# A change to a kernel

A Trainium2 kernel in raw Bass. Each change is traced through the code before it is run; then its result is given, and at the end why.

## The inputs

From the reference program:

~~~python
kernel_name = 'mk_gnn_preln_d2_gnn_r8_dc8ca7'
~~~

The reference program's inputs, by name, type and shape:

~~~text
x: float32 [1250, 768]
src: int32 [20000]
dst: int32 [20000]
edge_type_34: int32 [20000]
L0_gnn_W1: float32 [1024, 768]
L0_gnn_att_src1: float32 [8, 128]
L0_gnn_att_dst1: float32 [8, 128]
L0_gnn_b1: float32 [1024]
L0_gnn_W2: float32 [768, 1024]
L0_gnn_att_src2: float32 [1, 768]
L0_gnn_att_dst2: float32 [1, 768]
L0_gnn_b2: float32 [768]
L1_gnn_W_rel: float32 [34, 768, 768]
L1_gnn_W_root: float32 [768, 768]
L1_gnn_b_rgcn: float32 [768]
L1_gnn_W_gcn: float32 [768, 768]
L1_gnn_b_gcn: float32 [768]
~~~

## The kernel

This version passes the check below. Parts that the changes do not touch are left out, as marked.

~~~python
import concourse.bass as bass
from concourse import mybir
from contextlib import ExitStack
import math
P = 128
NODES = 1250
DIM = 768
EDGES = 20000
HEADS, HEAD_DIM = 8, 128
RELATIONS = 34
NEG_SLOPE = 0.2
SOFTMAX_EPS = 1e-16
# ... lines 13 to 15 left out
NT = -(-NODES // P)
LAST = NODES - (NT - 1) * P
NP = NT * P
KD = DIM // P
HID = HEADS * HEAD_DIM
KH = HID // P
HCOLS = HEAD_DIM + 1
EP, EC = 125, EDGES // 125
REL_TILES = (EDGES - RELATIONS) // P + 1 + RELATIONS
REL_TILES += REL_TILES % 2
REL_ROOM = REL_TILES + NT
RING_E = 12
FIRST = 48
GT = 4
GROUPS = (EDGES - NT) // (GT * P) + 1 + NT
GROUPS += -GROUPS % 4
GROUPS_MIN = -(-EDGES // (GT * P))
HEAVY, HEAVY_ROOM = 4096.0, 8
assert EDGES < HEAVY * HEAVY_ROOM and NT * HEAVY_ROOM <= P
WALK = 16
WALKS = GROUPS * GT // WALK
S_SECOND, W_SECOND, W_PAIRS = 5, 0, 4
DST_TILES = GROUPS * GT
F_SRC, F_DLOC, F_REL, F_DREL, FIELDS = 0, 1, 2, 3, 4
TABLE_COLS = -(-REL_TILES // P)
CC = NP + RELATIONS
def gnn_kernel(nc, x, src, dst, etype, W1, as1, ad1, b1, W2, as2, ad2, b2,
               Wrel, Wroot, brg, Wgcn, bgcn, out):
    f32, bf16, i32, i16 = mybir.dt.float32, mybir.dt.bfloat16, mybir.dt.int32, mybir.dt.int16
    f32r = mybir.dt.float32r
    ALU, ACT, AX = mybir.AluOpType, mybir.ActivationFunctionType, mybir.AxisListType
    ds = bass.ds
    def dram(name, shape, dt=f32):
        return nc.dram_tensor(name, shape, dt, kind="Internal").ap()
    slot_table = dram("slot_table", (NP * RELATIONS, 1), i32)
    uv_rows = dram("uv_rows", (2 * HEADS * NT, P))
    m_rows = dram("m_rows", (2 * HEADS * NT, P))
    m2_rows = dram("m2_rows", (2 * NT, P))
    inv_count = dram("inv_count", (NP * RELATIONS, 1))
# ... lines 55 to 60 stand in the diff
        return v.rearrange("(o n) -> o n", o=1).to_broadcast([P, n])
    begins = {}
    top = ExitStack()
    with top:
        def holder(stack):
            def sb(name, shape, dt=f32):
                tensor = stack.enter_context(nc.sbuf_tensor(name, shape, dt))
                begins[name] = nc.sbuf_base - math.prod(shape[1:]) * (2 if dt in (bf16, i16) else 4)
                return tensor
# ... lines 70 to 73 left out
        def over(name, home, at, shape, dt=f32r):
            return nc.alloc_sbuf_tensor_at(name, shape, dt, offset=begins[home] + 4 * at)
        PS = top.enter_context(nc.psum_tensor("PS", [P, 8, 512], f32))
        PSf = PS[:, :, :].rearrange("p b n -> p (b n)")
        def banks(b, n):
            return PSf[:, b * 512:b * 512 + n]
        iota = keep("iota", [P, P])
        iota16 = keep("iota16", [P, NP], i16)
        pidx = keep("pidx", [P, 1])
# ... lines 83 to 90 left out
        rtab = keep("rtab", [P, REL_ROOM])
        rtab_i = rtab[:, :].bitcast(i32)
# ... lines 93 to 96 left out
        weight_at = keep("weight_at", [P, DST_TILES], i32)
# ... lines 98 to 101 left out
        n_groups = keep("n_groups", [1, 1], i32)
        group_tile = keep("group_tile", [1, GROUPS + 1], i32)
        weight = keep("weight", [P, DST_TILES])
# ... lines 105 to 108 left out
        x2 = region_x[:, :].rearrange("p (j i) -> p j i", i=DIM)
# ... lines 110 to 113 left out
        acc = region_h[:, 0:NT * DIM].rearrange("p (j c) -> p j c", c=DIM)
        s_chain, links = sem("dve_chain"), [0]
        def chain(dve):
            def link(ins):
                links[0] += 1
                ins.then_inc(s_chain, 1)
                dve.wait_ge(s_chain, links[0])
# ... lines 121 to 128 left out
        s_moved, moves = sem("sync_dma_done"), [0]
        def all_moved(sp, n):
            moves[0] += n
            sp.wait_ge(s_moved, 16 * moves[0])
        s_sld = [sem(f"slots_gathered{u}") for u in range(2)]
        s_wload = [sem(f"weights_gathered{u}") for u in range(2)]
        def walk(pool, groups, chunks, table, index, result, done):
            for c in chunks:
                with pool.If(groups > c * (WALK // GT)):
                    if c >= 2:
                        pool.wait_ge(done[c % 2], c // 2 * (16 * WALK))
                    for t in range(c * WALK, (c + 1) * WALK):
                        pool.indirect_dma_start(result[:, t:t + 1], None, table,
                                                bass.IndirectOffsetOnAxis(index[:, t:t + 1], 0)).then_inc(done[c % 2], 16)
        def walk_done(pool, groups, done):
            chunks = pool.snap((groups + (WALK // GT - 1)) // (WALK // GT))
            pool.wait_ge(done[0], pool.snap((chunks + 1) // 2 * (16 * WALK)))
            pool.sem_inc(s_go, 1)
            pool.wait_ge(done[1], pool.snap(chunks // 2 * (16 * WALK)))
            pool.sem_inc(s_go, 1)
# ... lines 149 to 170 left out
        def split_project_pe(pe, pj, source, input_ready, xhi, xlo, whi, wlo):
            def turn(j):
                pe.wait_ge(input_ready[0], input_ready[1](j))
                if j:
                    pe.wait_ge(pj.moved, j)
                for k in range(pj.k):
                    last = nc.tensor.transpose(banks(0, 1024)[:, k * P:(k + 1) * P],
                                               source(j)[:, k * P:(k + 1) * P], ident[:, :])
                last.then_inc(pj.turned, 1)
            turn(0)
            for j in range(NT):
# ... lines 182 to 186 left out
                for k in range(pj.k):
                    for n, (x_, w_) in enumerate(((xhi, whi), (xhi, wlo), (xlo, whi))):
                        at = 0
# ... lines 190 to 206 left out
        CT = holder(counts_life)("CT", [P, NT, NP])
        region_p = holder(counts_life)("region_p", [P, NT * NP])
# ... lines 209 to 213 left out
        with ExitStack() as st:
# ... lines 215 to 238 left out
            before = sb("before", [P, NT])
# ... lines 240 to 269 left out
            UV = ((0, 512), (512, 512), (1024, NP - 1024))
# ... lines 271 to 278 left out
                def _(sp):
                    for n, v in enumerate((src, dst, etype)):
                        sp.dma_start(ids[:EP, n, :], v.rearrange("(p c) -> p c", c=EC)).then_inc(s_ids, 16)
                    sp.dma_start(w1, W1.rearrange("(h c) i -> c h i", c=P)).then_inc(s_w1, 16)
                    sp.dma_start(x_sb[:, 0:NT - 1, :], x[0:(NT - 1) * P, :].rearrange("(j p) i -> p j i", p=P)).then_inc(s_x, 16)
                    sp.wait_ge(s_pad, 1)
                    sp.dma_start(x_sb[:LAST, NT - 1, :], x[(NT - 1) * P:NODES, :]).then_inc(s_x, 16)
                    with nc.allow_non_contiguous_dma(reason="attention vectors as columns"):
                        sp.dma_start(att2[:, :, 0], as2.rearrange("o (k p) -> p (o k)", p=P)).then_inc(s_p2, 16)
                        sp.dma_start(att2[:, :, 1], ad2.rearrange("o (k p) -> p (o k)", p=P)).then_inc(s_p2, 16)
                    sp.wait_ge(s_foldd, 1)
                    sp.dma_start(w2_early, W2.rearrange("(o p) c -> p o c", p=P)).then_inc(s_w2r, 16)
                    sp.wait_ge(s_uvr, 3)
                    sp.dma_start(uv_rows.rearrange("(r j) p -> r (j p)", j=NT), uvT).then_inc(s_moved, 16)
                    all_moved(sp, 1)
                @block.gpsimd
                def _(pool):
                    pool.memset(attc[:, :, :].rearrange("p h c -> p (h c)"), 0.0).then_inc(s_attz, 1)
                    pool.memset(x_sb[:, NT - 1, :], 0.0).then_inc(s_pad, 1)
                    pool.iota(iota16[:, :], [[1, NP]], base=0, channel_multiplier=0).then_inc(s_const, 1)
                    pool.iota(iota[:, :], [[1, P]], base=0, channel_multiplier=0,
                              allow_small_or_imprecise_dtypes=True).then_inc(s_const, 1)
                    pool.iota(pidx[:, :], [[1, 1]], base=0, channel_multiplier=1,
                              allow_small_or_imprecise_dtypes=True).then_inc(s_const, 1)
                    pool.wait_ge(s_attz, 1)
                    diagonal = attc[:, :, :].rearrange("p h c -> p (h c)")
                    with nc.allow_non_contiguous_dma(reason="attention vectors as columns"):
                        pool.dma_start(diagonal[:, 0::2 * HEADS + 2], as1.rearrange("h c -> c h")).then_inc(s_att, 16)
                        pool.dma_start(diagonal[:, 1::2 * HEADS + 2], ad1.rearrange("h c -> c h")).then_inc(s_att, 16)
# ... lines 308 to 312 left out
                    def move(j):
                        act.wait_ge(s_t0, j + 1)
                        nc.scalar.copy(h0T[:, j, :, :].rearrange("p k n -> p (k n)"),
                                       banks(2 * (j % 2), KD * P)).then_inc(s_m0, 1)
# ... lines 317 to 456 left out
                    def turn(j):
                        pe.wait_ge(s_h0, j + 1)
                        if j >= 2:
                            pe.wait_ge(s_m0, j - 1)
                        for k in range(KD):
                            last = nc.tensor.transpose(banks(2 * (j % 2), 1024)[:, k * P:(k + 1) * P],
                                                       x_sb[:, j, k * P:(k + 1) * P], ident[:, :])
                        last.then_inc(s_t0, 1)
# ... lines 465 to 542 left out
        with ExitStack() as st:
            sb = holder(st)
            with ExitStack() as st2:
# ... lines 546 to 559 left out
                with nc.Block() as block:
                    @block.sync
                    def _(sp):
                        sp.wait_ge(s_inv, 1)
                        sp.dma_start(inv_count.rearrange("(j p r) o -> p j (r o)", p=P, r=RELATIONS), inv[:, :, :]).then_inc(s_moved, 16)
                        all_moved(sp, 1)
                    @block.scalar
                    def _(act):
                        groups = act.value_load(n_groups[0:1, 0:1], min_val=0, max_val=GROUPS)
                        with act.Fori(0, GROUPS // 2) as i:
                            with act.If(i * 2 < groups):
                                for g in range(2):
                                    def distances(u):
                                        e = etab[:, ds(i * (2 * GT) + u, 1), :].rearrange("p o f -> p (o f)")
                                        nc.scalar.activation(far_dst[:, u, :], iota[:, :], ACT.Abs,
                                                             bias=e[:, F_DLOC:F_DLOC + 1], scale=-1.0).then_inc(s_far, 1)
# ... lines 576 to 578 left out
                                    for q in range(GT):
# ... lines 580 to 582 left out
                                        nc.scalar.activation(hot_dst[:, g * GT + q, :], far_dst[:, g * GT + q, :], ACT.Relu,
                                                             bias=ones[:, 0:1], scale=-1.0).then_inc(s_hotd, 1)
                        act.wait_ge(s_deg, 1)
                        nc.scalar.activation(deg[:, :], deg[:, :], ACT.Sqrt).then_inc(s_sqrt, 1)
                        for k in range(NT):
                            act.wait_ge(s_cT, k + 1)
                            nc.scalar.copy(CT[:, k, :], banks(3 * (k % 2), NP)).then_inc(s_cTe, 1)
                    @block.vector
                    def _(dve):
# ... lines 592 to 596 left out
                        groups = dve.value_load(n_groups[0:1, 0:1], min_val=0, max_val=GROUPS)
                        def add(n1, used, added, g):
                            at = dve.value_load(group_tile[0:1, ds(n1, 1)], min_val=0, max_val=NT - 1)
# ... lines 600 to 638 left out
                    def _(pe):
# ... lines 640 to 644 left out
                        groups = pe.value_load(n_groups[0:1, 0:1], min_val=0, max_val=GROUPS)
# ... lines 646 to 674 left out
        with ExitStack() as st:
# ... lines 676 to 690 left out
            hn = [part.rearrange("p (j c) -> p j c", c=HEAD_DIM) for part in (
                region_p[:, UPPER + 4 * NP:UPPER + 5 * NP], region_h[:, HA:HA + NP])]
# ... lines 693 to 696 left out
            s_vm = [sem("vm_row0"), sem("vm_row1")]
            s_sub, s_exp, s_mul, s_mm = (sem(n) for n in ("shifted", "exped", "probs", "head_tile_done"))
# ... lines 699 to 704 stand in the diff
                        sp.dma_start(b1c[:, :], b1.rearrange("(k p) -> p k", p=P)).then_inc(s_b1, 16)
                    mr = m_rows.rearrange("(c h j) p -> h c (j p)", c=2, j=NT)
                    halves = m_rows.rearrange("(c f r) p -> f r c p", c=2, f=2)
                    def store_maxima(f):
                        sp.wait_ge(s_rows, f + 1)
                        sp.dma_start(halves[f:f + 1].rearrange("o r c p -> (o r) c p"), m_sb[:, f, :, :]).then_inc(s_moved, 16)
                        all_moved(sp, 1)
# ... lines 712 to 729 left out
                def _(act):
# ... lines 731 to 746 left out
                    def ready(h):
                        act.wait_ge(s_ht, h + 1)
                        nc.scalar.activation(hA[:, :, h, 0:HEAD_DIM], banks(4 * (h % 2), NP).rearrange("p (j c) -> p j c", j=NT),
                                             ACT.Relu, bias=b1c[:, h:h + 1]).then_inc(s_h1, 1)
                    act.wait_ge(s_b1, 16)
                    for h in range(HEADS):
                        for k in range(NT):
                            act.wait_ge(s_sub, h * NT + k + 1)
                            nc.scalar.activation(tt[:, k % SLOTS, 0:NODES], tt[:, k % SLOTS, 0:NODES], ACT.Exp,
                                                 bias=u_neg[:, h, k:k + 1]).then_inc(s_exp, 1)
# ... lines 757 to 763 left out
                def _(dve):
# ... lines 765 to 770 left out
                    def maxima(f):
# ... lines 772 to 779 left out
                        v.scalar_tensor_tensor(shifted[:, 1, hs, :], vd, NEG_SLOPE, mz, ALU.mult, ALU.subtract).then_inc(s_M, 1)
# ... lines 781 to 799 left out
                    for h in range(HEADS):
# ... lines 801 to 810 left out
                        for k in range(NT):
# ... lines 812 to 814 left out
                            v.scalar_tensor_tensor(tt[:, k % SLOTS, 0:NODES], tt[:, k % SLOTS, 0:NODES], BIG, CT[:, k, 0:NODES],
                                                   ALU.min, ALU.mult).then_inc(s_mul, 1)
# ... lines 817 to 820 left out
                def _(pe):
# ... lines 822 to 868 left out
        with ExitStack() as st:
# ... lines 870 to 910 left out
            with nc.Block() as block:
                @block.gpsimd
                def _(pool):
                    groups = pool.value_load(n_groups[0:1, 0:1], min_val=GROUPS_MIN, max_val=GROUPS)
                    pool.wait_ge(s_slots, 16)
                    walk(pool, groups, range(S_SECOND), slot_table, slot_at, slot_of, s_sld)
                @block.sync
                def _(sp):
                    for k in range(KH):
                        sp.dma_start(w2[:, k, :, :], W2[:, k * P:(k + 1) * P].rearrange("(o p) c -> p o c", p=P)).then_inc(s_w2, 16)
                    sp.wait_ge(s_tables, 1)
                    sp.dma_start(slot_table.rearrange("(j p r) o -> p j (r o)", p=P, r=RELATIONS),
                                 pairi[:, 0, :, :]).then_inc(s_slots, 16)
                    fill = msg_dram.rearrange("(t p) o -> t p o", p=P)
                    used = sp.value_load(n_rel_tiles[0:1, 0:1], min_val=1, max_val=REL_TILES)
                    with sp.Fori(0, REL_TILES // 2) as i:
                        with sp.If(i * 2 >= used):
                            for u in range(2):
                                sp.dma_start(fill[ds(i * 2 + u, 1), :, :].rearrange("o p n -> (o p) n"),
                                             CT[:, 0, 0:DIM]).then_inc(s_fill, 16)
                        with sp.If(i * 2 < used):
                            sp.sem_inc(s_fill, 32)
# ... lines 933 to 963 left out
                def _(dve):
# ... lines 965 to 1033 left out
                    v.scalar_tensor_tensor(shifted2[:, 1, :], uv2[:, 1, :], NEG_SLOPE, Mz2[:, :],
                                           ALU.mult, ALU.subtract).then_inc(s_M2, 1)
                    def relations(j):
                        return range(j * RQ, min(RELATIONS, (j + 1) * RQ))
                    def one_hots(j):
# ... lines 1039 to 1042 left out
                        if n:
# ... lines 1044 to 1047 left out
                            v.tensor_tensor(tile_src[:, 0:n, :, :], hot.to_broadcast([P, n, NN, 2]),
                                            src_parts[:, :, :].unsqueeze(1).to_broadcast([P, n, NN, 2]), ALU.mult).then_inc(s_hp, 1)
                    def sources(j):
                        at = [dve.value_load(rel_base[0:1, r:r + 1], min_val=0, max_val=REL_TILES - 1) for r in relations(j)]
# ... lines 1052 to 1066 left out
                def _(pe):
# ... lines 1068 to 1071 left out
                    pieces = [(k, at, w) for k in range(KH) for at, w in spans]
# ... lines 1073 to 1133 left out
        with ExitStack() as st:
# ... lines 1135 to 1139 left out
            work = [(region_p if home == "region_p" else region_h)[:, at:at + 512] for home, at in homes]
            plo = [over(f"plo{u}", home, at, [P, 512]) for u, (home, at) in enumerate(homes)]
            phi = [over(f"phi{u}", home, at + 512, [P, 512]) for u, (home, at) in enumerate(homes)]
            BATCH = ((0, 4), (4, 3), (7, 3))
            UNITS = NT * len(BATCH)
# ... lines 1145 to 1148 left out
            EDGES_AT, ROOT_LAST, PARTS_FROM = 1536, 2304, 3328
            root_lo = over("root_lo", "CT", 0, [P, KD - 1, NP])
            root_hi = over("root_hi", "CT", (KD - 1) * NP, [P, KD - 1, NP])
            root_lo5 = over("root_lo5", "region_h", REST + 2048, [P, DIM])
            root_hi5 = over("root_hi5", "region_p", ROOT_LAST, [P, DIM])
            root_parts = [(CT[:, k, 0:DIM], root_hi[:, k, 0:DIM], root_lo[:, k, 0:DIM]) for k in range(KD - 1)]
            root_parts.append((b2row, root_hi5[:, :], root_lo5[:, :]))
            own = sb("own", [P, 2, KD, P], f32r)
            shared = over("shared", "region_p", 0, [P, 2, KD, P])
# ... lines 1158 to 1166 stand in the diff
                return wparts[:, slot, at:at + n * DIM].rearrange("p o n -> p (o n)")
            wraw = region_h[:, NT * DIM:NT * DIM + KD * DIM].rearrange("p (k o) -> p k o", k=KD)
            gx = [over("edges", "present", 0, [P, DIM], f32)[:, :], region_p[:, EDGES_AT:EDGES_AT + DIM]]
            mo = CT[:, :, :].rearrange("p k d -> p (k d)")[:, 0:2 * DIM].rearrange("p (u c) -> p u c", c=DIM)
            TURNED, PRODUCT = (6, 0), (4, 2)
# ... lines 1172 to 1174 left out
            s_wr = [sem(f"wroot_in{n}") for n in range(KD // 2)]
            wroot = Wroot.rearrange("(k p) o -> p k o", p=P)
            s_tn, s_tm, s_tl, s_mt, s_mo, s_whi, s_wlo = (sem(n) for n in (
                "edges_turned", "edges_hi", "edges_lo", "messages_done", "messages_moved",
                "wrel_hi", "wrel_lo"))
            s_gx = [sem(f"edges_in{u}") for u in range(2)]
            s_ms = [sem(f"messages_stored{u}") for u in range(2)]
            TL = REL_TILES
# ... lines 1183 to 1187 left out
            rstd2 = sb("rstd2", [P, NT])
            nmr2 = sb("nmr2", [P, NT])
            s_x2, s_vh, s_sub2, s_exp2, s_mul2, s_ph, s_pl, s_used2, s_tile2, s_tk2 = (sem(n) for n in (
                "x_again", "values_high", "shifted2", "exped2", "probs2", "probs_high", "probs_split", "unit_used", "tile_done2",
                "tile_taken2"))
            s_mvb, s_lnb, s_hb = (sem(n) for n in ("ln2_stats", "ln2_scale", "h_ready"))
            s_hs = [sem("h_stored0"), sem("h_stored1")]
# ... lines 1195 to 1197 left out
            def finished(n):
                if n >= NT and n % NT == 1:
                    first, count = BATCH[n // NT - 1]
                    return range(first, first + count)
                return ()
            MEASURE, ROOT, ROWS = {}, {}, {}
            for b, (first, count) in enumerate(BATCH[:-1]):
                free = NT * (b + 1) + 1
                ROOT[free + count + 1] = b
                for q in range(count):
                    MEASURE[free + 1 + q] = first + q
                    ROWS[free + count + 2 + q] = first + q, b
            def tiles_of(b):
                return slice(BATCH[b][0], sum(BATCH[b]))
            def order(b):
                return FREE_ORDER if b == len(BATCH) - 1 else range(BATCH[b][1])
            FIRST_TURN, FIRST_MOVE, FIRST_REST = 2 * NT - 2, 2 * NT, 2 * NT + 1
            ROOT_HIGH = {UNITS - 5: (0,), UNITS - 4: (1,), UNITS - 3: (2,), UNITS - 2: (3,), UNITS - 1: (4, 5)}
            ROOT_LOW = {UNITS - 3: 0, UNITS - 2: 1, UNITS - 1: 2}
            with nc.Block() as block:
# ... lines 1218 to 1225 stand in the diff
                    sp.wait_ge(s_pad, 2)
                    sp.dma_start(x2[:, 0:NT - 1, :], x[0:(NT - 1) * P, :].rearrange("(j p) i -> p j i", p=P)).then_inc(s_x2, 16)
# ... lines 1228 to 1233 stand in the diff
                    sp.wait_ge(s_tn, 3)
                    sp.wait_ge(s_mul2, 2 * NT)
                    sp.dma_start(CT[:, 0:2, 0:DIM], wroot[:, 0:2, :]).then_inc(s_wr[0], 16)
                    sp.dma_start(CT[:, 2:4, 0:DIM], wroot[:, 2:4, :]).then_inc(s_wr[1], 16)
                    sp.dma_start(CT[:, 4, 0:DIM], wroot[:, 4, :]).then_inc(s_wr[2], 16)
                    sp.dma_start(b2row, wroot[:, KD - 1, :]).then_inc(s_wr[2], 16)
# ... lines 1240 to 1252 stand in the diff
                        sp.dma_start(wraw[:, :, :], wv[:, ds(r, 1), :, :].rearrange("p o k n -> p (o k) n")).then_inc(s_w, 16)
                    sp.wait_ge(s_w, 16 * RELATIONS)
                @block.gpsimd
# ... lines 1256 to 1288 stand in the diff
                        nc.scalar.copy(vhi[:, k, 0:DIM], hB[:, k, 0:DIM]).then_inc(s_vh, 1)
                    def exponential(n):
                        k, _, w = unit(n)
                        act.wait_ge(s_sub2, n + 1)
                        nc.scalar.activation(work[n % R2][:, 0:w], work[n % R2][:, 0:w], ACT.Exp,
                                             bias=u2n[:, k:k + 1]).then_inc(s_exp2, 1)
# ... lines 1295 to 1298 left out
                    def root(b):
                        act.wait_ge(s_mvb, sum(BATCH[b]))
                        nc.scalar.activation(rstd2[:, tiles_of(b)], mv2[:, tiles_of(b), 1], ACT.Sqrt, bias=eps_ln[:, :]).then_inc(s_sqrt, 1)
                    def rows_out(j, b):
# ... lines 1303 to 1310 stand in the diff
                        act.wait_ge(s_mt, t + (NT + 1))
                        nc.scalar.copy(ghi[u].rearrange("p k n -> p (k n)"), banks(TURNED[u], DIM)).then_inc(s_tm, 1)
# ... lines 1313 to 1317 left out
                        act.wait_ge(s_mo, t + (NT + 3))
                        act.dma_start(mv_[ds(t, 1), :, :].rearrange("o p n -> (o p) n"), mo[:, u, :]).then_inc(s_ms[u], 16)
# ... lines 1320 to 1325 stand in the diff
                        if n + 1 < NT:
                            value_high(n + 1)
                        if n + 1 < UNITS:
# ... lines 1329 to 1331 left out
                        if n == min(ROWS):
                            act.wait_ge(s_cto, 16)
# ... lines 1334 to 1351 stand in the diff
                        with act.If(c * (2 * CHUNK) < tiles):
                            with act.Fori(0, CHUNK) as in_chunk:
                                i = act.snap(c * CHUNK + in_chunk)
                                with act.If(i * 2 < tiles):
                                    for u in range(2):
                                        move(i * 2 + (u + 1), (u + 1) % 2)
                                        nxt = act.value_load(next_rel[0:1, ds(i * 2 + u, 1)], min_val=0, max_val=RELATIONS - 1)
                                        with act.If(nxt > 0):
# ... lines 1360 to 1362 left out
                    stored = act.snap((tiles + 1) // 2)
                    for u in range(2):
                        act.wait_ge(s_ms[u], stored * 16)
                        act.sem_inc(s_go_sp, 1)
                @block.vector
                def _(dve):
# ... lines 1369 to 1375 stand in the diff
                        if n >= R2:
                            dve.wait_ge(s_used2, n - R2 + 1)
                        v.scalar_tensor_tensor(work[n % R2][:, 0:w], row_a[:, cols], u2p[:, k:k + 1], row_b[:, cols],
                                               ALU.add, ALU.max).then_inc(s_sub2, 1)
                    def weigh(n):
                        k, cols, w = unit(n)
                        dve.wait_ge(s_exp2, n + 1)
                        v.scalar_tensor_tensor(work[n % R2][:, 0:w], work[n % R2][:, 0:w], BIG, CT[:, k, cols],
                                               ALU.min, ALU.mult).then_inc(s_mul2, 1)
# ... lines 1385 to 1396 left out
                    def take(j, q, complete):
# ... lines 1398 to 1401 left out
                        v.scalar_tensor_tensor(x2[:, j, :], o[:, 0:DIM], rden2[:, j:j + 1], x2[:, j, :], ALU.mult, ALU.add).then_inc(s_tk2, 1)
                    def take_nth(b, m):
# ... lines 1404 to 1407 left out
                        else:
                            dve.wait_ge(s_used2, NT * (b + 1))
                        take(first + q, q, lambda: None)
                    def measure(j):
                        dve.wait_ge(s_tk2, j + 1 if j < BATCH[-1][0] else NT)
                        for c in range(2):
                            last = v.bn_stats(stats2[:, c, :], x2[:, j, c * 384:(c + 1) * 384])
# ... lines 1415 to 1417 left out
                    def norm(b):
                        cols = tiles_of(b)
                        dve.wait_ge(s_sqrt, b + 3)
                        link(v.reciprocal(rstd2[:, cols], rstd2[:, cols]))
                        v.scalar_tensor_tensor(nmr2[:, cols], mv2[:, cols, 0], -1.0, rstd2[:, cols], ALU.mult, ALU.mult).then_inc(s_lnb, 1)
                    def rest(t, u):
                        dve.wait_ge(s_tm, t + (NT + 1))
                        v.tensor_tensor(glo[u].rearrange("p k n -> p (k n)"), banks(TURNED[u], DIM),
                                        ghi[u].rearrange("p k n -> p (k n)").bitcast(f32), ALU.subtract).then_inc(s_tl, 1)
                    def split(r, slot):
                        for k in range(0, KD, 2):
                            dve.wait_ge(s_whi, r * (KD // 2) + (KD + k // 2 + 1))
# ... lines 1430 to 1435 stand in the diff
                    def root_low(k):
                        dve.wait_ge(s_whi, k + 1)
# ... lines 1438 to 1442 left out
                    for n in range(UNITS):
                        last_free = finished(n)
                        if not last_free and n + 2 < UNITS:
# ... lines 1446 to 1450 left out
                        if last_free:
                            for m in range(BATCH[n // NT - 1][1]):
# ... lines 1453 to 1469 left out
                    take_nth(2, 2)
                    rest(1 - NT, 1)
# ... lines 1472 to 1482 stand in the diff
                        if j == BATCH[2][0]:
                            dve.wait_ge(s_hs[0], 8 * NT)
                            dve.wait_ge(s_hs[1], 8 * NT)
                        halves = acc[:, j, :].rearrange("p (k n) -> p k n", k=2), banks(PRODUCT[j % 2], DIM).rearrange("p (k n) -> p k n", k=2)
                        v.tensor_tensor(*halves, brow, ALU.add).then_inc(s_mo, 1)
                    with dve.Fori(0, TL // 2 // CHUNK) as c:
                        with dve.If(c * (2 * CHUNK) < tiles):
                            with dve.Fori(0, CHUNK) as in_chunk:
                                i = dve.snap(c * CHUNK + in_chunk)
# ... lines 1492 to 1497 stand in the diff
                                        with dve.If(i > 0):
                                            dve.wait_ge(s_ms[u], i * 16)
# ... lines 1500 to 1502 left out
                def _(pe):
                    for s in (s_tn, s_tl, s_mt, s_mo):
                        pe.sem_inc(s, 2)
                    def turn(t, u, piece):
                        pe.wait_ge(s_tl, t + (NT + 1))
                        for k in range(KD):
# ... lines 1509 to 1522 stand in the diff
                        products(t, u, ds(pe.snap((r + 1) % 2), 1))
                    def products(t, u, slot, between=None):
                        pe.wait_ge(s_tl, t + (NT + 3))
# ... lines 1526 to 1540 left out
                    for n in range(UNITS):
                        b, k = n // NT, n % NT
                        pe.wait_ge(s_pl, n + 1)
                        for place, q in enumerate(order(b) if k == NT - 1 else range(BATCH[b][1])):
                            if k == 0 and b:
                                pe.wait_ge(s_tk2, BATCH[b - 1][0] + q + 1)
# ... lines 1547 to 1550 left out
                            if k == NT - 1 and place < BATCH[b][1] - 1:
                                last.then_inc(s_tile2, 1)
                        last.then_inc(s_used2, 1)
# ... lines 1554 to 1559 left out
                        turn_row(1)
                    products(-NT, 0, None, second_row)
                    pe.wait_ge(s_tk2, NT)
# ... lines 1563 to 1579 stand in the diff
        wghi = holder(wgcn_life)("wghi", [P, KD, DIM], f32r)
        wglo = holder(wgcn_life)("wglo", [P, KD, DIM], f32r)
        bgrow = region_h[:, NT * DIM + 2 * NP:NT * DIM + 2 * NP + DIM]
# ... lines 1583 to 1589 left out
        heavy_row = heavy_at[:, 0:1].bitcast(i32)
        s_wg, s_wgh, s_wgl = sem("wgcn_in"), sem("wgcn_high"), sem("wgcn_split")
        with ExitStack() as st:
# ... lines 1593 to 1602 left out
            with nc.Block() as block:
# ... lines 1604 to 1606 left out
                def _(sp):
                    sp.dma_start(wg[:, :, :], Wgcn.rearrange("(k p) o -> p k o", p=P)).then_inc(s_wg, 16)
                    sp.dma_start(bgrow, vector_row(bgcn, DIM)).then_inc(s_biases, 16)
                    for j in range(2):
                        load_counts(sp, j)
                @block.gpsimd
                def _(pool):
                    groups = pairs(pool)
                    for n in range(GROUPS // 2):
                        with pool.If(groups > n * 2):
                            for u in range(RING):
                                t = n * RING + u
                                pool.wait_ge(s_us, t + 1)
                                pool.indirect_dma_start(mg[:, u, :], None, msg_dram,
                                                        bass.IndirectOffsetOnAxis(slot_of[:, t:t + 1], 0)).then_inc(s_mg[u], 16)
                @block.scalar
                def _(act):
                    act.wait_ge(s_wg, 16)
                    split_weights_high(act, wg, wghi, s_wgh)
                @block.vector
                def _(dve):
                    v = nc.vector
                    def add(n1, used, added, g):
                        at = dve.value_load(group_tile[0:1, ds(n1, 1)], min_val=0, max_val=NT - 1)
# ... lines 1631 to 1634 left out
                    def sums(i):
                        with dve.If(i * 2 < groups):
                            for u in range(RING):
                                t = i * RING + u
                                dve.wait_ge(s_us, t + 1)
                                v.tensor_scalar(hotd[:, u, :], iota16[:, 0:P], etab[:, ds(t, 1), F_DLOC], weight[:, ds(t, 1)],
                                                ALU.is_equal, ALU.mult).then_inc(s_hd, 1)
# ... lines 1642 to 1645 left out
                    groups = pairs(dve)
# ... lines 1647 to 1667 left out
                def _(pe):
                    pe.sem_inc(s_us, RING)
                    pe.sem_inc(s_ad, 2)
                    groups = pairs(pe)
# ... lines 1672 to 1689 left out
        with ExitStack() as st:
# ... lines 1691 to 1696 left out
            with ExitStack() as st2:
# ... lines 1698 to 1700 left out
                with nc.Block() as block:
                    @block.scalar
                    def _(act):
                        move_high(act, pj4, cThi, 0)
                        for j in range(NT):
                            if j + 1 < NT:
                                move_high(act, pj4, cThi, j + 1)
                            act.wait_ge(pj4.multiplied, j + 1)
                            nc.scalar.activation(Yhi[:, j, :], banks(2 + 3 * (j % 2), DIM), ACT.Identity,
                                                 scale=dinv[:, j:j + 1]).then_inc(s_yh, 1)
                    @block.vector
                    def _(dve):
                        v = nc.vector
                        dve.wait_ge(s_biases, 48)
                        move_low(dve, pj4, cThi, cTlo, 0)
                        for j in range(NT):
                            if j + 1 < NT:
                                move_low(dve, pj4, cThi, cTlo, j + 1)
                            v.tensor_tensor(x2[:, j, :], x2[:, j, :], bgrow, ALU.add)
                            dve.wait_ge(s_yh, j + 1)
                            v.scalar_tensor_tensor(Ylo[:, j, :], banks(2 + 3 * (j % 2), DIM), dinv[:, j:j + 1],
                                                   Yhi[:, j, :].bitcast(f32), ALU.mult, ALU.subtract).then_inc(pj4.taken, 1)
                    @block.tensor
                    def _(pe):
                        split_project_pe(pe, pj4, lambda j: acc[:, j, :], (s_wgl, lambda j: 1), cThi, cTlo, wghi, wglo)
# ... lines 1726 to 1742 left out
                    def _(sp):
                        for j in range(2, NT):
                            sp.wait_ge(s_ch, rounded(j - 2))
                            load_counts(sp, j)
                            store(sp, j - 2)
                        for j in range(NT - 2, NT):
                            store(sp, j)
                        all_moved(sp, NT)
                    @block.scalar
                    def _(act):
                        for j in range(NT):
                            act.wait_ge(s_self, j + 1)
                            if j >= 2:
                                act.wait_ge(s_fm, j - 1)
                            nc.scalar.copy(chi[:, j % 2, :, :].rearrange("p k d -> p (k d)"),
                                           craw[:, j % 2, :, :].rearrange("p k d -> p (k d)")).then_inc(s_ch, 1)
                            if j == 0:
                                act.wait_ge(s_hvp, 3)
                                nc.scalar.copy(heavy_y, banks(6, DIM)).then_inc(s_ch, 1)
                            if j == 1:
                                act.wait_ge(s_hv, 3)
                                nc.scalar.copy(heavy_hi, heavy_c[:, :]).then_inc(s_ch, 1)
# ... lines 1765 to 1785 left out
                    def _(pool):
                        pool.indirect_dma_start(heavy_c[:, :], None, count_rows,
                                                bass.IndirectOffsetOnAxis(heavy_row, 0)).then_inc(s_hvr, 16)
# ... lines 1789 to 1830 left out
~~~

## The check

Each version is built for the chip and then run in the instruction-level simulator with its race detector on. The run must end, and the outputs must be finite and agree with the reference within bounds. A version can fail by a data race, a semaphore race, a deadlock, NaN or inf, wrong values, a read of memory that it has not written, or a refusal by the build. The simulator fills memory that was never written with NaN and refuses most reads of bytes that still belong to an earlier tile. The race detector takes semaphore waits and drains, with what follows from them, as order. Queue order serves between TensorE's matmuls and transposes, except in the row-tile case below; on another engine it does not order a compute instruction's write after an earlier compute instruction's read, whatever the distance. It also counts as data races, when nothing orders them, two engines on one PSUM bank and 32-partition quadrant, reads included; two matmuls from different row tiles of one tiling mode into one bank and quadrant; and two Pool instructions in which different Q7 cores both read or both write the same 16 partitions, the cores being counted from each operand's start partition. A wait on an engine's compute instruction covers its earlier compute instructions. Most reads of SBUF or PSUM bytes last written under another tensor's name are refused, padding included.

## Change 1, to the kernel above

~~~diff
--- before.py
+++ after.py
@@ -55,6 +55,7 @@
     h_dram = dram("h_dram", (NP, DIM))
     ct_dram = dram("ct_dram", (P, NT * NP))
     msg_dram = dram("msg_dram", (REL_TILES * P, DIM))
+    rtab_rows = dram("rtab_rows", (P, REL_TILES + 2))
     def row_of(rows, r):
         return rows[r * NT:(r + 1) * NT, :].rearrange("(o a) b -> o (a b)", o=1).to_broadcast([P, NP])
     def vector_row(v, n):
@@ -699,6 +700,11 @@
             s_hn, s_den, s_inv1, s_ht, s_h1 = (sem(n) for n in (
                 "head_out", "head_sums", "head_inverse", "head_turned", "head_ready"))
             with nc.Block() as block:
+                @block.gpsimd
+                def _(pool):
+                    groups = pool.value_load(n_groups[0:1, 0:1], min_val=GROUPS_MIN, max_val=GROUPS)
+                    walk(pool, groups, range(WALKS), inv_count, weight_at, weight, s_wload)
+                    walk_done(pool, groups, s_wload)
                 @block.sync
                 def _(sp):
                     with nc.allow_non_contiguous_dma(reason="bias as columns"):
@@ -1158,9 +1164,23 @@
             ghi = [own[:, 0, :, :], shared[:, 0, :, :]]
             glo = [own[:, 1, :, :], shared[:, 1, :, :]]
             brow = CT[:, 0:2, DIM:DIM + DIM // 2]
-            later = [None] * BATCH[1][0] + [CT[:, NT - KD:NT, DIM:DIM + P]] * BATCH[1][1]
-            h_out = [later[j] or CT[:, 0:KD, j * P:(j + 1) * P] for j in range(BATCH[2][0])]
-            h_out += [acc[:, j, :].rearrange("p (k n) -> p k n", n=P) for j in range(BATCH[2][0], NT)]
+            h_out = [CT[:, 4 * (j // 2):4 * (j // 2) + 4, j % 2 * 192:j % 2 * 192 + 192] for j in range(BATCH[1][0])]
+            h_out += [CT[:, 2:NT, DIM:DIM + 96]] * BATCH[1][1]
+            h_out += [CT[:, 2 + q // 2 * 4:6 + q // 2 * 4, DIM + q % 2 * 192:DIM + q % 2 * 192 + 192] for q in range(BATCH[2][1])]
+            h_rows = [CT[:, 0:KD, 384:384 + P]] + [acc[:, j, :].rearrange("p (k n) -> p k n", n=P) for j in range(1, NT)]
+            WRITTEN = ["q0", "n0"] + [f"q{j}" for j in range(1, BATCH[2][0])] + ["n1", "n2", "n3"]
+            WRITTEN += [f"q{j}" for j in range(BATCH[2][0], NT)] + [f"n{j}" for j in range(4, NT)]
+            def written(what, j):
+                return WRITTEN.index(what + str(j)) + 1
+            quarter = sb("quarter", [P, 1])
+            ROWS_IN = REL_TILES + 2
+            QUARTER = DIM // 4
+            row_at = [rtab[:, 0:ROWS_IN], region_p[:, 3072:3072 + ROWS_IN],
+                      CT[:, NT - 1, 1024:1024 + ROWS_IN], region_p[:, 12544:12544 + ROWS_IN]]
+            tables_moved = moves[0] + 17
+            h_quarters = h_dram.rearrange("n (b c) -> (n b) c", b=4)
+            def by_quarter(ap):
+                return ap.rearrange("p (k b c) -> p b k c", b=4, c=32)
             wparts = over("wparts", "CT", 0, [P, 2, NT * NP])
             def part(slot, low, k, n):
                 at = PARTS_FROM + (low * KD + k) * DIM
@@ -1218,8 +1238,8 @@
                 @block.sync
                 def _(sp):
                     def store(j):
-                        sp.wait_ge(s_hb, j + 1)
-                        sp.dma_start(h_dram[j * P:(j + 1) * P, :].rearrange("p (k n) -> p k n", n=P), h_out[j]).then_inc(s_hs[j % 2], 16)
+                        sp.wait_ge(s_hb, written("q", j))
+                        sp.dma_start(h_dram[j * P:(j + 1) * P, :].rearrange("p (q n) -> p q n", q=8 if BATCH[1][0] <= j < BATCH[2][0] else 4), h_out[j]).then_inc(s_hs[j % 2], 16)
                     def stored(n):
                         for u in range(2):
                             sp.wait_ge(s_hs[u], 16 * ((n + 1 - u) // 2))
@@ -1228,6 +1248,8 @@
                     sp.dma_start(x2[:LAST, NT - 1, :], x[(NT - 1) * P:NODES, :]).then_inc(s_x2, 16)
                     sp.dma_start(b2row, vector_row(b2, DIM)).then_inc(s_biases, 16)
                     sp.dma_start(ct_dram, CT[:, :, :].rearrange("p k d -> p (k d)")).then_inc(s_cto, 16)
+                    sp.dma_start(rtab_rows, rtab[:, 0:ROWS_IN]).then_inc(s_moved, 16)
+                    all_moved(sp, 1)
                     for j in range(BATCH[1][0]):
                         store(j)
                     stored(BATCH[1][0])
@@ -1240,13 +1262,14 @@
                     for j in range(BATCH[1][0], BATCH[2][0]):
                         store(j)
                     sp.wait_ge(s_used2, UNITS)
-                    sp.dma_start(acc[:, 1, :], h_dram[P:2 * P, :]).then_inc(s_wr[0], 16)
-                    stored(BATCH[2][0])
-                    sp.dma_start(acc[:, 2:BATCH[2][0], :], h_dram[2 * P:BATCH[2][0] * P, :].rearrange("(j p) c -> p j c", p=P)).then_inc(s_wr[1], 16)
+                    for a in range(4):
+                        for b in range(4):
+                            sp.dma_start(row_at[a][32 * b:32 * b + 32, :], rtab_rows[32 * a:32 * a + 32, :]).then_inc(s_moved, 16)
                     sp.dma_start(brow, vector_row(brg, DIM).rearrange("p (k n) -> p k n", k=2)).then_inc(s_biases, 16)
                     sp.dma_start(wraw[:, :, :], wv[:, 0, :, :]).then_inc(s_w, 16)
                     for j in range(BATCH[2][0], NT):
                         store(j)
+                    all_moved(sp, 16)
                     with sp.Fori(1, RELATIONS) as r:
                         sp.wait_ge(s_wlo, r + KD)
                         sp.sem_inc(s_go_sp, 1)
@@ -1256,33 +1279,21 @@
                 def _(pool):
                     groups = pool.value_load(n_groups[0:1, 0:1], min_val=GROUPS_MIN, max_val=GROUPS)
                     walk(pool, groups, range(S_SECOND, WALKS), slot_table, slot_at, slot_of, s_sld)
-                    walk(pool, groups, range(W_SECOND), inv_count, weight_at, weight, s_wload)
                     walk_done(pool, groups, s_sld)
                     def gather(t):
                         pool.wait_ge(s_tn, NT + 1 + t)
-                        pool.indirect_dma_start(gx[t % 2], None, h_dram,
-                                                bass.IndirectOffsetOnAxis(rtab_i[:, t:t + 1], 0)).then_inc(s_gx[t % 2], 16)
-                    def weights(t0):
-                        c = t0 // WALK
-                        with pool.If(groups > c * (WALK // GT)):
-                            if t0 % WALK == 0 and c >= 2:
-                                pool.wait_ge(s_wload[c % 2], c // 2 * (16 * WALK))
-                            for t in range(t0, t0 + W_PAIRS):
-                                pool.indirect_dma_start(weight[:, t:t + 1], None, inv_count,
-                                                        bass.IndirectOffsetOnAxis(weight_at[:, t:t + 1], 0)).then_inc(s_wload[c % 2], 16)
+                        for a in range(4):
+                            pool.indirect_dma_start(gx[t % 2][:, a * QUARTER:(a + 1) * QUARTER], None, h_quarters,
+                                                    bass.IndirectOffsetOnAxis(row_at[a].bitcast(i32)[:, t:t + 1], 0)).then_inc(s_gx[t % 2], 16)
                     tiles = pairs(pool)
                     for u in range(2):
                         pool.wait_ge(s_hs[u], 8 * NT)
                     gather(0)
-                    at = W_SECOND * WALK
+                    gather(1)
                     for i in range(TL // 2):
                         with pool.If(tiles > i * 2):
-                            gather(i * 2 + 1)
                             gather(i * 2 + 2)
-                        if at < DST_TILES:
-                            weights(at)
-                            at += W_PAIRS
-                    walk_done(pool, groups, s_wload)
+                            gather(i * 2 + 3)
                 @block.scalar
                 def _(act):
                     def value_high(k):
@@ -1303,8 +1314,16 @@
                         act.wait_ge(s_lnb, b + 1)
                         if BATCH[1][0] < j < BATCH[2][0]:
                             act.wait_ge(s_hs[(j - 1) % 2], 16 * ((j + 1) // 2))
-                        nc.scalar.activation(h_out[j], x2[:, j, :].rearrange("p (k n) -> p k n", n=P), ACT.Relu, bias=nmr2[:, j:j + 1],
-                                             scale=rstd2[:, j:j + 1]).then_inc(s_hb, 1)
+                        source = by_quarter(x2[:, j, :])
+                        if BATCH[1][0] <= j < BATCH[2][0]:
+                            halves = h_out[j].rearrange("p (b g) n -> p b g n", g=2)
+                            pieces = [(halves[:, :, g, :], source[:, :, 3 * g:3 * g + 3, :]) for g in range(2)]
+                        else:
+                            pieces = [(h_out[j], source)]
+                        for to, of in pieces:
+                            last = nc.scalar.activation(to.rearrange("p b (k c) -> p b k c", c=32), of, ACT.Relu, bias=nmr2[:, j:j + 1],
+                                                        scale=rstd2[:, j:j + 1])
+                        last.then_inc(s_hb, 1)
                     mv_ = msg_dram.rearrange("(t p) o -> t p o", p=P)
                     def move(t, u):
                         act.wait_ge(s_tn, t + (NT + 3))
@@ -1320,6 +1339,9 @@
                     def root_high(k):
                         act.wait_ge(s_wr[k // 2], 16 if k < KD - 2 else 32)
                         nc.scalar.copy(root_parts[k][1], root_parts[k][0]).then_inc(s_whi, 1)
+                    def natural(j):
+                        nc.scalar.activation(h_rows[j], x2[:, j, :].rearrange("p (k n) -> p k n", n=P), ACT.Relu,
+                                             bias=nmr2[:, j:j + 1], scale=rstd2[:, j:j + 1]).then_inc(s_hb, 1)
                     value_high(0)
                     exponential(0)
                     for n in range(UNITS):
@@ -1334,18 +1356,28 @@
                             act.wait_ge(s_fill, 16 * REL_TILES)
                         if n in ROWS:
                             rows_out(*ROWS[n])
+                            if ROWS[n][0] == 0:
+                                natural(0)
                         high(n)
                         for part_k in ROOT_HIGH.get(n, ()):
                             root_high(part_k)
                         if n == FIRST_MOVE:
                             move(-NT, 0)
+                    act.wait_ge(s_used2, UNITS)
+                    for j in range(1, 4):
+                        natural(j)
                     move(1 - NT, 1)
+                    move(2 - NT, 0)
                     root(len(BATCH) - 1)
                     for j in range(BATCH[-1][0], NT):
                         rows_out(j, len(BATCH) - 1)
+                    natural(4)
                     tiles = pairs(act)
                     for j in range(1, NT):
-                        move(j + 1 - NT, (j + 1) % 2)
+                        if j > 1:
+                            move(j + 1 - NT, (j + 1) % 2)
+                        if 1 < j < NT - 3:
+                            natural(j + 3)
                         if j == 1:
                             split(0, slice(1, 2))
                     with act.Fori(0, TL // 2 // CHUNK) as c:
@@ -1369,7 +1401,9 @@
                     v = nc.vector
                     link = chain(dve)
                     v.memset(x2[:, NT - 1, :], 0.0).then_inc(s_pad, 1)
-                    v.tensor_copy(rtab_i, rtab[:, :])
+                    link(v.tensor_scalar(quarter[:, :], pidx[:, :], 32.0, None, ALU.is_ge))
+                    for first_part in (64.0, 96.0):
+                        link(v.scalar_tensor_tensor(quarter[:, :], pidx[:, :], first_part, quarter[:, :], ALU.is_ge, ALU.add))
                     v.tensor_copy(vhi[:, :, DIM:], ones[:, 0:2 * NT].rearrange("p (j c) -> p j c", c=2))
                     def larger(n):
                         k, cols, w = unit(n)
@@ -1430,6 +1464,10 @@
                             last = v.tensor_tensor(part(slot, 1, k, 2), wraw[:, k:k + 2, :].rearrange("p k n -> p (k n)"),
                                                    part(slot, 0, k, 2).bitcast(f32), ALU.subtract)
                         last.then_inc(s_wlo, 1)
+                    def turn(t, n, u):
+                        dve.wait_ge(s_gx[u], n)
+                        v.transpose(banks(TURNED[u], DIM).rearrange("p (k a i) -> p a k i", a=4, i=32),
+                                    gx[u].rearrange("p (a k i) -> p a k i", a=4, i=32)).then_inc(s_tn, 1)
                     def message(t, u):
                         dve.wait_ge(s_mt, t + (NT + 3))
                         v.tensor_copy(mo[:, u, :], banks(PRODUCT[u], DIM)).then_inc(s_mo, 1)
@@ -1472,11 +1510,16 @@
                     for j in range(BATCH[-1][0], NT):
                         measure(j)
                     norm(len(BATCH) - 1)
+                    dve.wait_ge(s_moved, 16 * tables_moved)
+                    for a in range(4):
+                        link(v.tensor_scalar(row_at[a].bitcast(i32), row_at[a], 4.0, quarter[:, 0:1], ALU.mult, ALU.add))
                     tiles = pairs(dve)
                     dve.wait_ge(s_biases, 32)
                     for j in range(NT):
                         if j:
                             rest(j + 1 - NT, (j + 1) % 2)
+                        if j + 2 >= NT:
+                            turn(j + 2 - NT, 64, j % 2)
                         if j == 1:
                             split(0, slice(1, 2))
                         dve.wait_ge(s_mt, j + 3)
@@ -1492,6 +1535,7 @@
                                 with dve.If(i * 2 < tiles):
                                     for u in range(2):
                                         rest(i * 2 + (u + 1), (u + 1) % 2)
+                                        turn(i * 2 + (u + 2), i * 64 + 128, u)
                                         nxt = dve.value_load(next_rel[0:1, ds(i * 2 + u, 1)], min_val=0, max_val=RELATIONS - 1)
                                         with dve.If(nxt > 0):
                                             split(nxt, ds(dve.snap((nxt + 1) % 2), 1))
@@ -1509,14 +1553,8 @@
                             last = nc.tensor.transpose(banks(TURNED[u], DIM)[:, k * P:(k + 1) * P], piece(k), ident[:, :])
                         last.then_inc(s_tn, 1)
                     def turn_row(j):
-                        if j == 0 or j >= BATCH[2][0]:
-                            pe.wait_ge(s_hb, j + 1)
-                        else:
-                            pe.wait_ge(s_wr[0 if j == 1 else 1], 32)
-                        turn(j - NT, j % 2, lambda k: h_out[0][:, k, :] if j == 0 else acc[:, j, k * P:(k + 1) * P])
-                    def turn_edges(t, n, u):
-                        pe.wait_ge(s_gx[u], n)
-                        turn(t, u, lambda k: gx[u][:, k * P:(k + 1) * P])
+                        pe.wait_ge(s_hb, written("n", j))
+                        turn(j - NT, j % 2, lambda k: h_rows[j][:, k, :])
                     def multiply(t, u):
                         r = pe.value_load(tile_rel[0:1, ds(t, 1)], min_val=0, max_val=RELATIONS - 1)
                         pe.wait_ge(s_wlo, r + (KD + 1))
@@ -1563,17 +1601,13 @@
                     for j in range(1, NT):
                         if j < NT - 1:
                             turn_row(j + 1)
-                        else:
-                            turn_edges(0, 16, 0)
                         products(j - NT, j % 2, None)
                     with pe.Fori(0, TL // 2 // CHUNK) as c:
                         with pe.If(c * (2 * CHUNK) < tiles):
                             with pe.Fori(0, CHUNK) as in_chunk:
                                 i = pe.snap(c * CHUNK + in_chunk)
                                 with pe.If(i * 2 < tiles):
-                                    turn_edges(i * 2 + 1, i * 16 + 16, 1)
                                     multiply(i * 2, 0)
-                                    turn_edges(i * 2 + 2, i * 16 + 32, 0)
                                     multiply(i * 2 + 1, 1)
         counts_life.close()
         wgcn_life = ExitStack()
~~~

### Trace

Step 1. Hunks in order.
- Hunk 1: new DRAM `rtab_rows`, 128 × (REL_TILES + 2).
- Hunk 2: the weight walk moves to Pool in the heads block.
- Hunk 3: new `h_out`, `h_rows`, `WRITTEN`, `quarter`, `row_at`, `h_quarters`.
- Hunks 4 to 6: SP `store` waits `written("q", j)`; `rtab` goes to DRAM and returns in 16 DMAs on `s_moved`; the reloads of acc[1..6], with their `s_wr` and `stored(7)` waits, go.
- Hunk 7: Pool gathers four quarters per tile, 64 increments.
- Hunks 8 to 10: ACT writes quarter-ordered rows, plus `natural` rows.
- Hunks 11 to 14: DVE builds `quarter` and the indices, and transposes gathered tiles into TURNED banks (6, 0).
- Hunks 15 and 16: PE loses `turn_edges`; `turn_row` waits `written("n", j)`.

Step 2. Constants: NT = 10; BATCH gives tiles 0..3, 4..6, 7..9; UNITS = 30. REL_TILES = 155 + 1 + 34 = 190, so ROWS_IN = 192. `region_p` 3072..3264 lies after `root_hi5` (2304..3072) and before PARTS_FROM = 3328. The parts end at 3328 + 12·768 = 12544, where the last two tables begin; 12544 + 192 = 12736 is below 12800. CT[9, 1024] is flat 9·1280 + 1024 = 12544. The tables fit.

Step 3. Does the gather plus transpose give the right layout? `quarter` is (p≥32)+(p≥64)+(p≥96) = p // 32. `row_at[a]` on partition 32b+i holds the row of edge 32a+i, times 4, plus b. The quarter row is ordered (k, c), as `by_quarter` writes it. Block (a, k) transposed puts feature 32b+c on the partition and edge 32a+i at column k·128+32a+i. For tiles 4..6 the two halves carry k 0..2 and 3..5, 96 columns each, stored as eight runs in that order. The values agree.

Step 4. `s_tn` now has two incrementing engines. PE gives 2 + 10 = 12. DVE `turn(0)` comes at j = 8 after `rest(-1, 1)`, which waits `s_tm` ≥ 10, hence `move(-1)`, hence `s_tn` ≥ 12. The PE increments are therefore all in before the first DVE one. `gather(2)` waits `s_tn` ≥ 13, which is `turn(0)`, so gx[0] is free when it is rewritten.

Step 5. DVE `turn(0)` writes banks 6 and 7, which DVE `rest(-2, 0)` read at j = 7. What orders the write after that read? The old PE turn waited `s_tl` ≥ t+NT+1; the new turn waits only `s_gx`. At j = 7 DVE waits `s_mt` ≥ 10, products(-3), which needed `s_tl` ≥ 10, that is rest(-3). At j = 8 `rest(-1)` waits move(-1), which waits turn_row(9) (`s_tl` ≥ 10, again rest(-3)) and `s_mt` ≥ 10. `gather(0)` waits `s_tn` ≥ 11 and `s_hs`, neither of which includes rest(-2). No `s_tl` ≥ 11 appears in the chain. DVE queue order does not order a compute instruction's write after an earlier compute instruction's read under the check, so this is an unordered write after read in PSUM.

In the middle of the loop the case differs: `rest(2i+1)` waits move(2i+1), which waits DVE's own turn(2i+1), and that covers rest(2i). The same holds for turn(1) at j = 9, through rest(0) and turn(0). Only the first turn is bare.

Step 6. `h_out` reuse on ACT. Tiles 4, 5, 6 share `CT[:, 2:NT, DIM:DIM + 96]`: rows 2..9, columns 768..863. Tile 7 (q = 0) is rows 2..5, columns 768..959; tile 8 rows 2..5, columns 960..1151; tile 9 rows 6..9, columns 768..959. Tiles 7 and 9 overlap tile 6's buffer, where tiles 7..9 formerly went to `acc`.

`rows_out` waits `s_hs` only under `if BATCH[1][0] < j < BATCH[2][0]`, so for j = 5 and 6. For j = 6 that is the store of tile 5. For j = 7 it takes no such wait.

Is store(6) waited for elsewhere? ROWS for tile 6 is at n = 21 + 3 + 2 + 2 = 28; SP then issues store(6), reading CT[2:10, 768:864]. ACT continues with `s_used2` ≥ 30, natural(1..3), move(-9), move(-8), root(2) on `s_mvb`, then rows_out(7) on `s_lnb`. move(-8) waits `s_tn` ≥ 5, turn_row(2), which now waits only `s_hb` and `s_tl`. The removed path was exactly `stored(BATCH[2][0])` followed by the `s_wr[1]` reload on which turn_row(2) waited. DVE waits `s_hs` only in its loop at j = 7, after norm(2). The `s_wr` DMAs that root_high awaits are issued before store(4), and the wait on one DMA's semaphore says nothing of a later one. DVE does wait `s_moved` for the tables, issued after store(6), but only after norm(2). So ACT writes CT[2:6, 768:864] while the DMA of tile 6 may still be reading it.

Step 7. Remaining places. `natural(0)` writes CT[0:6, 384:512]; the quarter rows of tiles 0..3 keep to columns 0..383, and the Wroot load waits `s_tn` ≥ 3, turn_row(0). `brow` uses CT[0:2], clear of rows 2..9. The WRITTEN order q0, n0, q1..q6, n1..n3, q7..q9, n4..n9 matches ACT's program. The index write on DVE follows `s_moved` at moves + 17, all sixteen table DMAs and the store. Pool reads the indices after `s_tn` ≥ 11, which implies rest(-4), after the linked index writes. The writer of `weight_at` before the heads block is in left-out lines; nothing is concluded from it.

Step 8. No circular wait shows: SP stores tiles 7..9 before its `all_moved(sp, 16)`, and DVE's `s_moved` wait needs only DMAs issued before that. The layout would give right values. Two unordered pairs stand: rows_out(7) and rows_out(9) over the buffer that store(6) reads, met first, and `turn(0)` over the banks that rest(-2) read. The detector looks for missing order rather than for damage, so the forecast is a data race, on CT in SBUF first.

Verdict before the run: it fails with a data race (chance of passing: 5 in 100).

### Result

The version failed with a data race.

~~~text
RaceCondition: Single-core race (core 0)
WRITE(CT) without proper synchronization with prior op READ(CT) that updates h_stored0 to 64, but this WRITE only waited on h_stored0 >= 48. The prior op is SDMA packets on HWDGE queue of SP (qSPDynamicHW) engines 0,1,2,3,4,5,6,7,8,9,10,11,12,13,14,15 (#116 on engine 0).
Prior Instruction I-6933 :  SP DMACopy wait:S[h_ready]>=8 out=[dt.float32@h_dram_set+589824:[[96, 1024], [1, 1], [1, 96]]] in=[dt.float32@CT_set+3328:[[12800, 128], [1280, 8], [1, 96]]] queue=qSPDynamicHW mode=Copy oob_is_err=True cce_op=AluOpType.bypass single_packet=False ant_dge_precooked=False  update:S[h_stored0]+=16
Current Instruction I-10496 : ACT Activation wait:S[ln2_scale]>=3 out=[dt.float32@CT_set+3328:[[12800, 128], [1280, 4], [1, 192]]] in=[dt.float32@region_x_set+5376:[[7680, 128], [32, 4], [128, 6], [1, 32]], dt.float32@nmr2_set+7:[[10, 128], [1, 1]], dt.float32@rstd2_set+7:[[10, 128], [1, 1]], 0] func=ActivationFunctionType.Relu  update:S[h_ready]++1
~~~

## Trying a fix

Step 6 found it: I-10496 is `rows_out(7)`, I-6933 is `store(6)`, and the write knows `s_hs[0]` only at 48, not 64. The repair extends the guarded wait to tile 7. Step 5's bare `turn(0)` is mended too, by a wait on `s_tl`.

~~~diff
--- before.py
+++ after.py
@@ -1313,5 +1313,5 @@
                     def rows_out(j, b):
                         act.wait_ge(s_lnb, b + 1)
-                        if BATCH[1][0] < j < BATCH[2][0]:
+                        if BATCH[1][0] < j <= BATCH[2][0]:
                             act.wait_ge(s_hs[(j - 1) % 2], 16 * ((j + 1) // 2))
                         source = by_quarter(x2[:, j, :])
@@ -1467,4 +1467,5 @@
                     def turn(t, n, u):
                         dve.wait_ge(s_gx[u], n)
+                        dve.wait_ge(s_tl, t + (NT + 2))
                         v.transpose(banks(TURNED[u], DIM).rearrange("p (k a i) -> p a k i", a=4, i=32),
                                     gx[u].rearrange("p (a k i) -> p a k i", a=4, i=32)).then_inc(s_tn, 1)
~~~

For j = 7 the existing expressions give `s_hs[0]` >= 64, the end of `store(6)`; tile 9 follows on the same engine. `turn(t)` now waits for `rest(t - 1)`, already issued, hence also for `rest(t - 2)` on its banks. SP issues `store(6)` without needing tile 7, so no cycle arises. The main risk is a fault further on, in the gather loop or its last padded tile, which the run had not reached. Chance of passing: 77 in 100.

The patched version passed the check.

The run confirms that both waits together satisfy the check; neither hunk was run alone, and the version was not run on a chip. The first cures the reported fault at tile 7. The second demands `s_tl` ≥ 12 at `turn(0)`, where 11 would cover rest(-2); rest(-1) is thus waited for too, a little more order than needed. The gather and transpose scheme stays whole.

## Why change 1 failed

The rule that decides the case is the check's: an engine's write over the source of a DMA on SP's queue needs a semaphore wait that places it after the DMA's read. Here the store's full completion count gives that order. Before the change tile 7 went to `acc`, so its write and store(6) had no bytes in common.

The second fault falls under the check's rule that, outside TensorE, queue order does not order a compute instruction's write after an earlier compute instruction's read. Before the change PE did the turn behind a wait on `s_tl`.

On a chip the DMA could read tile 7's values as tile 6, since by the Trainium skill's page on DMA only the full completion count shows that a DMA has finished; harm is possible, not run.

The trace in hindsight. Step 6 decided it and names the reported pair, store(6) against rows_out(7). The counts recompute: tile 6 is written at n = 28, turn_row(2) brings `s_tn` to 5, and the DVE's `s_hs` waits stand at j = 7, after norm(2). The second fault, step 5, also recomputes: rest(-2) brings `s_tl` to 11, while the chain before turn(0) reaches 10. The message does not show it, and no run left it in place with the first fault mended, so it stays likely and not run. The patched version does not have it: its wait demands 12 at t = 0. The writer of `weight_at` stood in left-out lines, and step 7 concluded nothing from it; the passing run leaves no fault there for the check. Its pass also supports the layout of step 3.

To carry over. When a change moves a staging buffer onto memory that an earlier DMA store still reads, work out for each new writer which store last used those columns, and check that something the writer waits for comes after that store's reads, such as the store's full count, above all where the wait is guarded by an index range. When a transpose moves to the engine that last read the target bank, look for the wait that went with the old engine.
